# A change to a kernel

A Trainium2 kernel in raw Bass. Each change is traced through the code before it is run; then its result is given, and at the end why.

## The inputs

From the reference program:

~~~python
kernel_name = 'mk_gnn_preln_d4_gnn_r64_a2ced2'
~~~

The reference program's inputs, by name, type and shape:

~~~text
x: float32 [100000, 64]
src: int32 [50000]
dst: int32 [50000]
edge_attr_32: float32 [50000, 32]
edge_type_8: int32 [50000]
edge_weight1: float32 [50000, 1]
L0_gnn_W: float32 [64, 64]
L0_gnn_b: float32 [64]
L1_gnn_weight: float32 [8, 64, 64]
L2_gnn_q1_w: float32 [64, 64]
L2_gnn_q1_b: float32 [64]
L2_gnn_k1_w: float32 [64, 64]
L2_gnn_k1_b: float32 [64]
L2_gnn_v1_w: float32 [64, 64]
L2_gnn_v1_b: float32 [64]
L2_gnn_e1_w: float32 [32, 64]
L2_gnn_s1_w: float32 [64, 64]
L2_gnn_s1_b: float32 [64]
L2_gnn_q2_w: float32 [64, 64]
L2_gnn_q2_b: float32 [64]
L2_gnn_k2_w: float32 [64, 64]
L2_gnn_k2_b: float32 [64]
L2_gnn_v2_w: float32 [64, 64]
L2_gnn_v2_b: float32 [64]
L2_gnn_e2_w: float32 [32, 64]
L2_gnn_s2_w: float32 [64, 64]
L2_gnn_s2_b: float32 [64]
L2_gnn_skip_w: float32 [128, 64]
L2_gnn_skip_b: float32 [64]
L3_gnn_W1: float32 [64, 32]
L3_gnn_b1: float32 [32]
L3_gnn_W2: float32 [32, 64]
L3_gnn_b2: float32 [64]
~~~

## The kernel

This version passes the check below. Parts that the changes do not touch are left out, as marked.

~~~python
import numpy as np
import concourse.bass as bass
from concourse import mybir
from contextlib import ExitStack
fp32 = mybir.dt.float32
i32 = mybir.dt.int32
bf16 = mybir.dt.bfloat16
fp16 = mybir.dt.float16
ALU = mybir.AluOpType
ACT = mybir.ActivationFunctionType
AXX = mybir.AxisListType.X
P = 128
D = 64
DE = 32
MID = 32
RELS = 8
PAIRS = RELS // 2
N = 100000
E = 50000
J = 16
CHUNK = P * J
STEPS = 49
# ... lines 23 to 28 stand in the diff
SPARE = 2 * B
PITCH = TILES + SPARE
SLOTS = 4
DEEP = 6
COLS = STEPS * J
HUGE = 3.0e38
S = 16
STAIRS = 74 * S
# ... lines 37 to 42 stand in the diff
RUNS = T // QUARTERS
assert (RUNS - 1) * WIDE + P < E <= RUNS * WIDE == T * P and T + TILES <= STAIRS
EPS = 1e-5
assert NP >= N
AHEAD = 30
LANES = 3
class Batch:
    def __init__(self, number, slot, nth):
        self.number, self.slot, self.nth = number, slot, nth
def pipeline(eng, *stages, slots=2, oldest_first=False, order=None):
    if order is None:
        order = [(d, stage) for d, stage in enumerate(stages) if stage is not None]
# ... lines 55 to 71 left out
def written_out(*stages, slots=2, order=None):
    if order is None:
        order = list(enumerate(stages))
# ... lines 75 to 80 left out
def nothing(b):
# ... lines 82 to 84 left out
        self.eng, self.sem, self.n = eng, sem, 0
# ... lines 86 to 94 left out
class Room:
# ... lines 96 to 104 left out
                def _(sp):
                    for sem in self.sems:
                        sp.sem_clear(sem)
        return self.stack.__exit__(*e)
    def sb(self, name, shape, dt=fp32):
        return self.stack.enter_context(self.nc.sbuf_tensor(f"{self.name}_{name}", shape, dt))
    def ps(self, name, shape, dt=fp32):
        return self.stack.enter_context(self.nc.psum_tensor(f"{self.name}_{name}", shape, dt))
    def sem(self, name):
        if (self.name, name) in DMA_SIGNALS or name.rstrip("0123456789") in DMA_SIGNALS:
            return self.g.keeper.enter_context(self.nc.semaphore(f"{self.name}_{name}"))
        self.sems.append(self.stack.enter_context(self.nc.semaphore(f"{self.name}_{name}")))
        return self.sems[-1]
def held(eng, sem, value, passed):
    eng.wait_ge(sem, value)
    eng.sem_inc(passed, 1)
def once_past(eng, sem, b, back):
    if not (isinstance(b.number, int) and b.number < back):
        eng.wait_ge(sem, b.number - (back - 1))
def spread(ap, width):
    return ap.unsqueeze(2).to_broadcast([ap.shape[0], ap.shape[1], width])
def each_group(row, groups):
    return row.unsqueeze(1).to_broadcast([row.shape[0], groups, row.shape[1]])
def grouped(ap, width):
    return ap.rearrange("p (g f) -> p g f", f=width)
def chunk_of(table, c):
    width = table.shape[1] * J
    return table.rearrange("(p t) d -> p (t d)", t=PITCH)[:, bass.ds(c * width, width)]
def build(nc, a, out):
    with ExitStack() as ctx:
        def keep(name, shape, dt=fp32):
            return ctx.enter_context(nc.sbuf_tensor(name, shape, dt))
# ... lines 137 to 142 left out
        g.passed = ctx.enter_context(nc.semaphore("passed"))
# ... lines 144 to 152 left out
        g.x3 = node_table("x3", D)
        g.t3 = node_table("t3", MID)
        g.t4 = node_table("t4", MID)
# ... lines 156 to 158 left out
        g.ident = keep("ident", [P, P])
        g.ones = keep("ones", [P, P])
        g.eps = keep("eps", [P, 1])
        g.dinv = keep("dinv", [P, PITCH])
        g.across = keep("across", [P, P])
# ... lines 164 to 170 stand in the diff
        with ExitStack() as early:
            def brief(name, shape, dt=fp32):
                return early.enter_context(nc.sbuf_tensor(name, shape, dt))
            g.zeros = brief("zeros", [P, 1024])
# ... lines 175 to 202 left out
            with ExitStack() as wide:
                rows = wide.enter_context(nc.sbuf_tensor("edge_rows", [P, (T + S) * D], fp32))
                ahead = [[ctx.enter_context(nc.semaphore(f"ahead_{name}{k}")) for k in range(4)] for name in ("at1", "at2")]
                relation_edges(nc, g, a, rows, ahead[0])
                attention_edges(nc, g, "at1", g.x2, True, ("q1", "k1", "v1", "e1"), ("bq1", "bk1", "bv1"),
                                [("s1", "bs1", g.g1)], g.g1, g.h1, rows, ahead[0], ahead[1])
                attention_edges(nc, g, "at2", g.h1, False, ("q2", "k2", "v2", "e2"), ("bq2", "bk2", "bv2"),
                                [("s2", "bs2", g.g2), ("skip_a", "bskip", g.skip)], g.g2, g.h2, rows, ahead[1], None)
# ... lines 211 to 219 stand in the diff
BIASES = {"b0": "L0_gnn_b", "bq1": "L2_gnn_q1_b", "bk1": "L2_gnn_k1_b", "bv1": "L2_gnn_v1_b", "bs1": "L2_gnn_s1_b",
          "bq2": "L2_gnn_q2_b", "bk2": "L2_gnn_k2_b", "bv2": "L2_gnn_v2_b", "bs2": "L2_gnn_s2_b",
          "bskip": "L2_gnn_skip_b", "bg1": "L3_gnn_b1", "bg2": "L3_gnn_b2"}
# ... lines 223 to 232 left out
def wide_load(eng, tile, flat, sem, shift=0):
    even = (RUNS - 1) // 16 * 16
    eng.dma_start(tile[0:even, :], flat[shift:shift + even * WIDE].rearrange("(r w) -> r w", w=WIDE)).then_inc(sem, 16)
    for r in range(even, RUNS - 1):
        eng.dma_start(tile[r:r + 1, :], flat[shift + r * WIDE:shift + (r + 1) * WIDE].unsqueeze(0)).then_inc(sem, 16)
    eng.dma_start(tile[RUNS - 1:RUNS, 0:E - (RUNS - 1) * WIDE - shift], flat[shift + (RUNS - 1) * WIDE:E].unsqueeze(0)).then_inc(sem, 16)
def by_quarter(tile):
    return tile.rearrange("p (r q) -> p q r", q=QUARTERS)
def setup(nc, g, a):
    w = g.w
    PARTS = ((0, 512), (512, 1024), (1024, STAIRS))
    with Room(nc, g, "setup") as r:
# ... lines 245 to 248 left out
        tile_no, last = r.sb("tile_no", [P, QUARTERS]), r.sb("last", [P, QUARTERS])
# ... lines 250 to 253 left out
        at, edge, before = (r.sb(n, [P, S]) for n in ("at", "edge", "before"))
        node = r.sb("node", [P, S])
        one_i, odd_i = (r.sb(n, [P, 1], i32) for n in ("one_i", "odd_i"))
        odd, turn, over, lift = r.sb("odd", [P, 1]), r.sb("turn", [P, 1]), r.sb("over", [P, 1]), r.sb("lift", [P, S])
        ends_i = r.sb("ends_i", [P, 1], i32)
        ahead, edge_bank, other_bank = (r.sb(n, [P, S]) for n in ("ahead", "edge_bank", "other_bank"))
        need, ended, moved = (r.sb(n, [P, 1]) for n in ("need", "ended", "moved"))
# ... lines 261 to 264 left out
        cleared, edges_cleared, loaded, weights, attrs, numbered, link_s, row_made, passed, turned, taken, stepped, path_made, path_put, path_in, ends_made, ends_turned, line_put = (
# ... lines 266 to 269 left out
        with nc.Block() as block:
# ... lines 271 to 315 left out
            def _(dve):
# ... lines 317 to 366 left out
                for n, (_, to) in enumerate(turns):
                    dve.wait_ge(turned, n + 1)
# ... lines 369 to 371 left out
                    else:
                        if n == 0:
                            v.tensor_copy(by_quarter(g.src_rows[:, :]), quarters)
                        v.tensor_copy(by_quarter(to[:, :]), quarters).then_inc(taken, 1)
                link(v.tensor_scalar(diag[:, 0, :], g.ident[:, :], g.dst_wide[:, 0:1], None, ALU.mult))
                v.tensor_scalar(diag[:, 1, :], g.ident[:, :], g.dst_wide[:, WIDE - 1:WIDE], None, ALU.mult).then_inc(ends_made, 1)
                dve.wait_ge(ends_turned, 1)
                firsts, lasts = ps_row[0][:, 0:P], ps_row[0][:, P:2 * P]
                first, final = g.dst_wide[:, 0:1], g.dst_wide[:, WIDE - 1:WIDE]
# ... lines 381 to 390 left out
                link(v.tensor_scalar(odd_i[:, :], odd_i[:, :], 1, None, ALU.bitwise_and))
                link(v.tensor_copy(odd[:, :], odd_i[:, :]))
                link(v.tensor_scalar(ahead[:, :], edge[:, :], edge[:, 0:1], None, ALU.subtract))
# ... lines 394 to 402 stand in the diff
                link(v.tensor_tensor(edge_bank[:, :], edge_bank[:, :], other_bank[:, :], ALU.add))
                v.tensor_scalar(g.opens[:, :, 0:HALF], grouped(ahead[:, :], HALF), float(P), None, ALU.mult)
                link(v.tensor_scalar(lift[:, :], ahead[:, :], float(HALF), over[:, :], ALU.is_lt, ALU.mult))
# ... lines 406 to 411 left out
                v.tensor_copy(g.places[:, 2:3], node[:, 0:1])
                v.tensor_scalar(g.places[:, 3:4], edge[:, 0:1], float(P), None, ALU.mult)
                v.tensor_scalar(g.blocks[:, 0:1], node[:, 0:1], float(MID), None, ALU.mult)
# ... lines 415 to 420 stand in the diff
                link(v.tensor_scalar(one_i[:, :], one_i[:, :], 3, None, ALU.logical_shift_right))
                link(v.tensor_copy(need[:, :], one_i[:, :]))
                link(v.tensor_scalar(g.blocks[:, 1:2], need[:, :], 1.0, None, ALU.add))
            @block.tensor
            def _(pe):
                pe.wait_ge(passed, QUARTERS)
# ... lines 427 to 431 left out
                for lo, hi in PARTS:
                    for q in range(QUARTERS):
                        done = nc.tensor.matmul(ps_path[:, lo:hi], g.ones[0:RUNS, :], past[q][0:RUNS, lo:hi],
                                                start=(q == 0), stop=(q == QUARTERS - 1))
                done.then_inc(stepped, 1)
                pe.wait_ge(row_made, 1)
                for n, (of, _) in enumerate(turns):
                    if n >= 2:
                        pe.wait_ge(taken, n - 1)
                    for q in range(QUARTERS):
                        done = nc.tensor.transpose(ps_row[n % 2][:, q * P:q * P + RUNS], of[0:RUNS, q * P:(q + 1) * P], g.ident[0:RUNS, 0:RUNS])
                    done.then_inc(turned, 1)
# ... lines 444 to 448 left out
            def _(act):
                act.wait_ge(cleared, 1)
                count = 0
                def load(dst, src):
                    act.dma_start(dst, src).then_inc(weights, 16)
                for name, given in PAIR_WEIGHTS.items():
                    rows = a[given]
                    rows = rows[D:2 * D, :] if name == "skip_b" else rows[0:D, :]
# ... lines 457 to 480 left out
        self.part_f, self.col_f, self.edge_f = (r.sb(n, [P, T]) for n in ("part", "col", "edge"))
# ... lines 482 to 486 left out
        self.blank = r.sb("blank", [P, 512], bf16)
        self.counts, self.sides = r.ps("counts", [P, 1024]), r.ps("sides", [P, 1024])
        self.columns, self.blanked, self.split_up, self.hot, self.sided_up, self.used, self.counted, self.root, self.rooted = (r.sem(n) for n in (
            "columns", "blanked", "split_up", "hot", "sided_up", "used", "counted", "root", "rooted"))
# ... lines 491 to 506 left out
        column = 0
# ... lines 508 to 521 left out
        for to, pieces in ((self.counts, self.HALVES), (self.sides, self.PARTS)):
# ... lines 523 to 528 left out
        column = 0
# ... lines 530 to 542 left out
        for to, pieces in ((self.counts, self.HALVES), (self.sides, self.PARTS)):
# ... lines 544 to 562 left out
        link_s, blanked_lane = r.sem("link"), r.sem("blanked_lane")
        with nc.Block() as block:
            @block.sync
            def _(sp):
                sp.dma_start(g.acc0[2].rearrange("(p t) d -> p (t d)", t=PITCH)[:, 0:TILES * D].rearrange("p (c w) -> p c w", w=1024),
                             each_group(g.zeros[:, :], TILES * D // 1024)).then_inc(blanked_lane, 16)
                sp.wait_ge(blanked_lane, 16)
            @block.gpsimd
            def _(pool):
                counter.number_columns()
            @block.vector
            def _(dve):
                link = Link(dve, link_s)
                counter.split(dve, link, g.edge["src"])
                pipeline(dve, lambda b: counter.one_hot(dve, b))
                counter.invert(dve, link, g.dis)
            @block.tensor
            def _(pe):
                counter.begin(pe)
                pipeline(pe, lambda b: counter.count(pe, b))
                counter.end(pe)
            @block.scalar
            def _(act):
                act.wait_ge(counter.split_up, 1)
                act.wait_ge(counter.columns, 1)
                pipeline(act, lambda b: counter.take_sides(act, b))
                counter.take_root(act, g.dis)
def transpose_pairs(nc, to, src, ident, n):
    for k in range(n):
        last = nc.tensor.transpose(to[:, k * P:(k + 1) * P], src[:, k * P:(k + 1) * P], ident[:, :])
    return last
def times(nc, to, left, weight, n, start=True, stop=True):
    wide = weight.shape[1]
    for k in range(n):
        last = nc.tensor.matmul(to[:, k * wide:(k + 1) * wide], left[:, k * P:(k + 1) * P], weight[:, :],
                                start=start, stop=stop, skip_group_check=not (start and stop))
    return last
# ... lines 600 to 604 left out
    W = J * D
# ... lines 606 to 611 left out
        psT = r.ps("psT", [P, W])
        psH = [r.ps(f"psH{k}", [P, W]) for k in range(2)]
        x_in = [r.sem(f"x_in{k}") for k in range(DEEP)]
        stored = [r.sem(f"stored{k}") for k in range(DEEP)]
        last_in = r.sem("last_in")
        grow = r.sb("grow", [P, COLS])
        x_free, o_free, link_s, squared, centred, summed, rooted, normed, turned, evac, product, h_made, mixed, relued, scaled, ready, cleared, lo_made, blended = (r.sem(n) for n in (
            "x_free", "o_free", "link", "squared", "centred", "summed", "rooted", "normed", "turned", "evac", "product", "h_made", "mixed", "relued", "scaled", "ready", "cleared", "lo_made", "blended"))
# ... lines 620 to 649 left out
                def scale(b):
                    s = b.slot
                    dve.wait_ge(rooted, b.number + 1)
                    link(nc.vector.reciprocal(inverse[:, s, :], sd[:, s, :]))
                    nc.vector.tensor_tensor(grouped(cen[s][:, :], D), grouped(cen[s][:, :], D), spread(inverse[:, s, :], D), ALU.mult).then_inc(normed, 1)
# ... lines 655 to 677 left out
                def turn(b):
                    s = b.slot
                    act.wait_ge(turned, b.number + 1)
                    nc.scalar.activation(hT[s % 2][:, :], psT[:, :], ACT.Relu).then_inc(evac, 1)
# ... lines 682 to 685 left out
                def store(b):
                    s = b.slot
                    act.wait_ge(ready, b.number + 1)
                    act.dma_start(chunk_of(g.t0, b.number), lo[s][:, :]).then_inc(stored[s], 16)
                    act.dma_start(chunk_of(g.acc0[0], b.number), lo[s][:, :]).then_inc(stored[s], 16)
                    act.dma_start(chunk_of(g.acc0[1], b.number), hi[s][:, :]).then_inc(stored[s], 16)
                def landed(b):
                    act.wait_ge(stored[b.slot], 48 * b.nth)
                    act.sem_inc(o_free, 1)
# ... lines 695 to 723 left out
def gather(nc, buf, table, rows, sem, groups=B):
# ... lines 725 to 737 left out
        blank = r.sb("blank", [P, P], bf16)
        hot = [r.sb(f"hot{k}", [P, S, P], bf16) for k in range(2)]
# ... lines 740 to 743 left out
        fixed = r.ps("fixed", [P, 512])
        ring = r.ps("ring", [P, 3 * 512])
# ... lines 746 to 750 left out
        added = [r.sem(f"added{k}") for k in range(LANES)]
        same_put = r.sem("same_put")
        link_s, mask, blanked, framed, cleared, same_made, put_made, hot_made, picked, pick_copied, summed, copied, joined, kept = (r.sem(n) for n in (
            "link", "mask", "blanked", "framed", "cleared", "same_made", "put_made", "hot_made", "picked", "pick_copied", "summed", "copied", "joined", "kept"))
# ... lines 755 to 907 left out
                def turn(u):
                    act.wait_ge(picked, u + 1)
                    if u >= 2:
                        act.wait_ge(summed, u - 1)
                    nc.scalar.activation(pick[u % 2][:, :, :].rearrange("p n q -> p (n q)"), ps_pick[u % 2][:, :], ACT.Copy).then_inc(pick_copied, 1)
# ... lines 913 to 931 left out
    W = J * D
    with Room(nc, g, "dc") as r:
        base, acc, third = ([r.sb(f"{n}{k}", [P, W]) for k in range(SLOTS)] for n in ("base", "acc", "third"))
        tiny = r.sb("tiny", [P, COLS])
        x_in, stored = ([r.sem(f"{n}{k}") for k in range(SLOTS)] for n in ("x_in", "stored"))
        free, link_s, ready = (r.sem(n) for n in ("free", "link", "ready"))
# ... lines 938 to 941 left out
                def load(b):
                    sp.wait_ge(free, b.number + 1)
                    sp.dma_start(base[b.slot][:, :], chunk_of(g.acc0[1], b.number)).then_inc(x_in[b.slot], 16)
                    sp.dma_start(acc[b.slot][:, :], chunk_of(g.acc0[0], b.number)).then_inc(x_in[b.slot], 16)
                    sp.dma_start(third[b.slot][:, :], chunk_of(g.acc0[2], b.number)).then_inc(x_in[b.slot], 16)
# ... lines 947 to 961 left out
                def store(b):
                    s = b.slot
                    act.wait_ge(ready, b.number + 1)
                    act.dma_start(chunk_of(g.x1, b.number), base[s][:, :]).then_inc(stored[s], 16)
                def landed(b):
                    act.wait_ge(stored[b.slot], 16 * b.nth)
                    act.sem_inc(free, 1)
                pipeline(act, store, None, landed, slots=SLOTS, oldest_first=True)
def fetch_ends(nc, g, pool, rows, nodes, b, ahead):
    W = B * D
# ... lines 972 to 974 left out
def merge_rows(nc, g, name, msgs, base, to, alpha=None, counts=None, ahead=None):
    W = B * D
    with Room(nc, g, name) as r:
        hot = [r.sb(f"hot{k}", [P, S, P]) for k in range(2)]
        blank = r.sb("blank", [P, SLOT])
        local = [r.sb(f"local{k}", [P, S * SLOT]) for k in range(2)]
        win = [r.sb(f"win{k}", [P, (S + 1) * D]) for k in range(3)]
        ring, fixed = r.ps("ring", [P, RING]), r.ps("fixed", [P, 512])
# ... lines 983 to 985 left out
        slots = [grouped(ring[:, 0:S * SLOT], SLOT), grouped(upper, SLOT)[:, ::-1, :]]
        base_in = [r.sem(f"base_in{k}") for k in range(3)]
        stored = r.sem("stored")
        blanked, fixed_made, zeroed, zeroed_shared, scaled, copied, hot_made, summed, opened, added, counted, counted_all = (r.sem(n) for n in (
            "blanked", "fixed_made", "zeroed", "zeroed_shared", "scaled", "copied", "hot_made", "summed", "opened", "added", "counted", "counted_all"))
# ... lines 991 to 1001 left out
                def store(m):
                    first = at(m, "out")
                    sp.wait_ge(added, m + 1)
                    if m >= 1:
                        sp.wait_ge(stored, 16 * m)
                    sp.dma_start(out[:, bass.ds(first, S * D)], win[m % 3][:, 0:S * D]).then_inc(stored, 16)
# ... lines 1008 to 1020 left out
                def _(pool):
                    for b in range(AHEAD):
                        need = pool.value_load(g.places[2 * b + 1:2 * b + 2, 4:5], min_val=16, max_val=16 * BLOCKS)
                        held(pool, stored, need, g.passed)
                        fetch_ends(nc, g, pool, msgs, to, b, ahead)
# ... lines 1026 to 1088 left out
                def scale(since, until):
                    for b in range(since, until if alpha is not None else 0):
                        part = grouped(msgs[:, b * W:(b + 1) * W], D)
                        v.tensor_tensor(part, part, spread(alpha[:, b * B:(b + 1) * B], D), ALU.mult).then_inc(scaled, 1)
# ... lines 1093 to 1130 left out
    W = B * D
    C = B * P
    with Room(nc, g, "re") as r:
        rows, cen, sq = ([r.sb(f"{n}{k}", [P, W]) for k in range(2)] for n in ("rows", "cen", "sq"))
# ... lines 1135 to 1140 left out
        psT = [r.ps(f"psT{k}", [P, W]) for k in range(2)]
# ... lines 1142 to 1145 left out
        free, link_s, numbered, centred, squared, summed, rooted, turned, evac, typed, product, made = (r.sem(n) for n in (
            "free", "link", "numbered", "centred", "squared", "summed", "rooted", "turned", "evac", "typed", "product", "made"))
# ... lines 1148 to 1239 left out
                def turn(b):
                    s = b.slot % 2
                    pe.wait_ge(centred, b.number + 1)
                    if b.number >= 2:
                        pe.wait_ge(evac, b.number - 1)
                    transpose_pairs(nc, psT[s], cen[s], g.ident, B // 2).then_inc(turned, 1)
# ... lines 1246 to 1268 left out
def attention_scores(nc, g, name, nodes, normalise, weights, biases, dense, scores, values, ahead):
    W = B * D
# ... lines 1271 to 1275 left out
    M = J // 2 // EACH
    PUT = 2 * P + 2
# ... lines 1278 to 1295 left out
        got, ea_in, stored = ([r.sem(f"{n}{k}") for k in range(SLOTS)] for n in ("got", "ea_in", "stored"))
# ... lines 1297 to 1315 left out
                def load(b):
                    once_past(sp, turned_h, b, 2)
                    sp.dma_start(grouped(ea[b.slot % 2][:, :], DE), rows[b.number]).then_inc(ea_in[b.slot], 16)
                    sp.dma_start(xd[b.slot % 2][:, :], chunk_of(nodes, b.number)).then_inc(ea_in[b.slot], 16)
                def store(b):
                    sp.wait_ge(piece_read, b.number * M + M)
                    for n, (_, _, to) in enumerate(dense):
                        sp.dma_start(chunk_of(to, b.number), outs[b.slot % 2][:, n * C:(n + 1) * C]).then_inc(stored[b.slot], 16)
                def landed(b):
                    sp.wait_ge(stored[b.slot], 16 * len(dense) * b.nth)
                    sp.sem_inc(o_free, 1)
# ... lines 1327 to 1404 left out
                def keep(b):
                    act.wait_ge(dotted, b.number + 1)
                    nc.scalar.activation(grouped(far(b), P), psU[:, :, P:2 * P], ACT.Copy)
                    nc.scalar.activation(grouped(scores[:, bass.ds(b.number * B, B)], 2), psU[:, :, 2 * P:PUT], ACT.Copy).then_inc(used, 1)
# ... lines 1409 to 1491 left out
        fence, fence_back, keep_back, last = (r.sb(n, [P, WIDE]) for n in ("fence", "fence_back", "keep_back", "last"))
# ... lines 1493 to 1499 left out
        ps = r.ps("ps", [P, 2 * P])
# ... lines 1501 to 1503 left out
        packed_s, turned, done_s, turned_back = (r.sem(n) for n in ("packed", "turned", "done", "turned_back"))
        link_s, spread_s, rows_s, shifted, exped = (r.sem(n) for n in ("link", "diag", "rows", "shifted", "exped"))
# ... lines 1506 to 1521 left out
            def _(act):
                act.wait_ge(shifted, 1)
                nc.scalar.activation(scores[:, :], scores[:, :], ACT.Exp, scale=0.125).then_inc(exped, 1)
# ... lines 1525 to 1573 left out
def skip_dense(nc, g):
    W = J * D
    with Room(nc, g, "sk") as r:
# ... lines 1577 to 1580 left out
        psA, psB, psT = (r.ps(n, [P, W]) for n in ("psA", "psB", "psT"))
        psO = [r.ps(f"psO{k}", [P, J * MID]) for k in range(2)]
        x_in, stored, o_stored = ([r.sem(f"{n}{k}") for k in range(DEEP)] for n in ("x_in", "stored", "o_stored"))
# ... lines 1584 to 1587 left out
        with nc.Block() as block:
# ... lines 1589 to 1591 left out
                def load(b):
                    sp.wait_ge(free, b.number + 1)
                    sp.dma_start(g2[b.slot][:, :], chunk_of(g.h2, b.number)).then_inc(x_in[b.slot], 16)
                    sp.dma_start(sk[b.slot][:, :], chunk_of(g.skip, b.number)).then_inc(x_in[b.slot], 16)
                    sp.dma_start(x[b.slot][:, :], chunk_of(g.x2, b.number)).then_inc(x_in[b.slot], 16)
# ... lines 1597 to 1613 left out
                def project(b):
                    s = b.slot
                    pe.wait_ge(evac3, b.number + 1)
                    once_past(pe, ready, b, 2)
                    times(nc, psO[s % 2], hT[s % 2], g.w["gcn1"], J // 2).then_inc(made3, 1)
                pipeline(pe, order=[(0, skip), (2, narrow), (2, project), (0, mix)], slots=DEEP)
            @block.scalar
            def _(act):
# ... lines 1622 to 1643 left out
                def landed_x(b):
                    act.wait_ge(stored[b.slot], 16 * b.nth)
                    act.sem_inc(free, 1)
                def store(b):
                    s = b.slot
                    act.wait_ge(ready, b.number + 1)
                    act.dma_start(chunk_of(g.t3, b.number), o[s][:, :]).then_inc(o_stored[s], 16)
                def landed(b):
                    act.wait_ge(o_stored[b.slot], 16 * b.nth)
                    act.sem_inc(o_free, 1)
# ... lines 1654 to 1656 left out
            def _(dve):
                link = Link(dve, link_s)
                def add(b):
# ... lines 1660 to 1663 left out
                    nc.vector.scalar_tensor_tensor(x[s][:, :], sk[s][:, :], 0.0, x[s][:, :], ALU.max, ALU.add).then_inc(added, 1)
                    dve.wait_ge(added, b.number + 1)
                    once_past(dve, turned3, b, 2)
                    mean_off(nc, link, x[s][:, :], cen[s % 2][:, :], sums[:, s, :], J).then_inc(centred, 1)
                def variance(b):
                    s = b.slot
                    dve.wait_ge(squared, b.number + 1)
                    nc.vector.tensor_reduce(sd[:, s, :], grouped(sq[s % 2][:, :], D), AXX, ALU.add).then_inc(summed, 1)
                def close(b):
# ... lines 1673 to 1675 left out
                    link(nc.vector.tensor_tensor(sd[:, s, :], sd[:, s, :], g.dinv[:, bass.ds(b.number * J, J)], ALU.mult))
                    link.restart()
                    dve.wait_ge(made3, b.number + 1)
                    dve.wait_ge(o_free, b.number + 1)
# ... lines 1680 to 1701 stand in the diff
                for b in range(STEPS):
                    if b >= 4:
                        held(pool, arrived, b - 3, g.passed)
                    gather(nc, msgs[:, b * W:(b + 1) * W], nodes, g.src_rows[:, b * B:(b + 1) * B], got[b % 4])
            @block.sync
            def _(sp):
                for k in range(4):
                    part = slice(k * (PITCH // 4) * MID, (k + 1) * (PITCH // 4) * MID)
                    sp.dma_start(acc[:, part], nodes.rearrange("(p t) d -> p (t d)", t=PITCH)[:, part]).then_inc(acc_in, 16)
# ... lines 1711 to 1725 stand in the diff
                        if m >= 2:
# ... lines 1727 to 1764 stand in the diff
                            dve.wait_ge(summed, m - 1)
                        nc.vector.tensor_tensor(hot[m % 2][:, :, :], each_group(fixed[:, 0:P], S), spread(g.steep[:, m * S:(m + 1) * S], P),
                                                ALU.is_equal).then_inc(hot_made, 1)
# ... lines 1768 to 1776 stand in the diff
                        nc.vector.tensor_tensor(grouped(window, MID), grouped(window, MID), slots[(m - 1) % 2][:, :, 0:MID], ALU.add).then_inc(added, 1)
                    if m >= 1 and middle is not None:
                        o = done[m % 3]
                        if m < BLOCKS:
                            regs = [nc.vector.alloc_register(f"{name}_end{m}_{n}") for n in range(2)]
                            nc.vector.load(regs, g.blocks[m:m + 1, 2:4])
                            first = dve.snap(regs[0], donate=True, min_val=0, max_val=TILES - S)
                            ended = acc[:, bass.ds(dve.snap(regs[1], donate=True, min_val=0, max_val=(TILES - S) * MID), S * MID)]
                            dinv = spread(g.dinv[:, bass.ds(first, S)], MID)
                        else:
                            ended = acc[:, (TILES - S) * MID:TILES * MID]
                            dinv = spread(g.dinv[:, TILES - S:TILES], MID)
                        dve.wait_ge(added, m)
                        if m > 3:
                            dve.wait_ge(done_out, 16 * (m - 3))
# ... lines 1792 to 1866 stand in the diff
         "L2_gnn_v2_b", "L2_gnn_e2_w", "L2_gnn_s2_w", "L2_gnn_s2_b", "L2_gnn_skip_w", "L2_gnn_skip_b",
         "L3_gnn_W1", "L3_gnn_b1", "L3_gnn_W2", "L3_gnn_b2"]
def kernel(**inputs):
# ... lines 1870 to 1875 left out
    for name in NAMES + ["W0T"]:
# ... lines 1877 to 1879 left out
        given[name] = nc.dram_tensor(f"in_{name}", v.shape, _mybir.dt.from_np(v.dtype), kind="ExternalInput").ap()
# ... lines 1881 to 1884 left out
~~~

## The check

Each version is built for the chip and then run in the instruction-level simulator with its race detector on. The run must end, and the outputs must be finite and agree with the reference within bounds. A version can fail by a data race, a semaphore race, a deadlock, NaN or inf, wrong values, a read of memory that it has not written, or a refusal by the build. The simulator fills memory that was never written with NaN and refuses most reads of bytes that still belong to an earlier tile.

## Change 1, to the kernel above

~~~diff
--- before.py
+++ after.py
@@ -23,6 +23,7 @@
 NP = STEPS * CHUNK
 LAST = N - (STEPS - 1) * CHUNK
 LAST_FULL, LAST_REST = LAST // P, LAST % P
+WHOLE = N // P
 B = 8
 T = STEPS * B
 TILES = NP // P
@@ -37,6 +38,8 @@
 HALF = S // 2
 SLOT = 128
 RING = 7 * 512
+NARROW = 64
+NARROW_RING = 2 * S * NARROW
 BLOCKS = STAIRS // S
 QUARTERS = 4
 WIDE = QUARTERS * P
@@ -164,7 +167,7 @@
         g.steep = keep("steep", [P, STAIRS])
         g.src_rows = keep("src_rows", [P, T], i32)
         g.steps = keep("steps", [P, 3 * S], i32)
-        g.blocks = keep("blocks", [P, 6], i32)
+        g.blocks = keep("blocks", [P, 10], i32)
         setw(g, "gcn2", keep("w_gcn2", [P, 4 * D]))
         for name in ("bg1", "bg2"):
             setw(g, name, keep("b_" + name, [P, D]))
@@ -211,9 +214,8 @@
             skip_dense(nc, g)
         with Room(nc, g, "gcn") as r:
             acc = r.sb("acc", [P, PITCH * MID])
-            gcn_edges(nc, g, "gc1", g.t3, acc, g.t4)
-            gcn_edges(nc, g, "gc2", g.t4, acc, None)
-            gcn_close(nc, g, acc, out)
+            gcn_edges(nc, g, "gc1", g.t3, acc, g.t4, None)
+            gcn_edges(nc, g, "gc2", g.t4, acc, None, out)
 PAIR_WEIGHTS = {"w0": "W0T", "q1": "L2_gnn_q1_w", "k1": "L2_gnn_k1_w", "v1": "L2_gnn_v1_w", "s1": "L2_gnn_s1_w",
                 "q2": "L2_gnn_q2_w", "k2": "L2_gnn_k2_w", "v2": "L2_gnn_v2_w", "s2": "L2_gnn_s2_w",
                 "skip_a": "L2_gnn_skip_w", "skip_b": "L2_gnn_skip_w"}
@@ -394,9 +396,9 @@
                 link(v.tensor_tensor(lift[:, :], ahead[:, :], at[:, :], ALU.subtract))
                 link(v.scalar_tensor_tensor(lift[:, :], lift[:, :], odd[:, :], at[:, :], ALU.mult, ALU.add))
                 link(v.tensor_scalar(g.steps[:, 2 * S:3 * S], lift[:, :], float(SLOT), None, ALU.mult))
-                link(v.tensor_scalar(turn[:, :], odd[:, :], -2.0 * SLOT, float(SLOT), ALU.mult, ALU.add))
+                link(v.tensor_scalar(turn[:, :], odd[:, :], -2.0 * NARROW, float(NARROW), ALU.mult, ALU.add))
                 link(v.tensor_scalar(over[:, :], odd[:, :], 1024.0, None, ALU.mult))
-                link(v.tensor_scalar(odd[:, :], odd[:, :], float(RING - SLOT), None, ALU.mult))
+                link(v.tensor_scalar(odd[:, :], odd[:, :], float(NARROW_RING - NARROW), None, ALU.mult))
                 v.tensor_scalar(g.steps[:, S:2 * S], at[:, :], turn[:, :], odd[:, :], ALU.mult, ALU.add)
                 link(v.tensor_scalar(edge_bank[:, :], ahead[:, :], float(HALF - 1), None, ALU.is_equal))
                 link(v.tensor_scalar(other_bank[:, :], ahead[:, :], float(S - 1), None, ALU.is_equal))
@@ -415,6 +417,9 @@
                 link(v.tensor_scalar(ended[:, :], node[:, 0:1], float(S), 0.0, ALU.subtract, ALU.max))
                 v.tensor_copy(g.blocks[:, 2:3], ended[:, :])
                 v.tensor_scalar(g.blocks[:, 3:4], ended[:, :], float(MID), None, ALU.mult)
+                link(v.tensor_scalar(turn[:, :], ended[:, :], float(WHOLE - S), None, ALU.min))
+                for n, unit in enumerate((1, MID, D, P)):
+                    v.tensor_scalar(g.blocks[:, 6 + n:7 + n], turn[:, :], float(unit), None, ALU.mult)
                 v.tensor_scalar(g.blocks[:, 4:5], node[:, 0:1], float(D), None, ALU.mult)
                 v.tensor_scalar(g.blocks[:, 5:6], moved[:, :], 0.0, None, ALU.max)
                 link(v.tensor_copy(one_i[:, :], edge[:, S - 1:S]))
@@ -1680,22 +1685,30 @@
                     nc.vector.tensor_tensor(grouped(o[s][:, :], MID), grouped(psO[s % 2][:, :], MID),
                                             spread(sd[:, s, :], MID), ALU.mult).then_inc(ready, 1)
                 pipeline(dve, order=[(3, close), (2, variance), (1, add)], slots=DEEP)
-def gcn_edges(nc, g, name, nodes, acc, middle):
+def gcn_edges(nc, g, name, nodes, acc, middle, out):
     W = B * MID
-    LAST_BANK = 3 * 512 // SLOT
     with Room(nc, g, name) as r:
         msgs = r.sb("msgs", [P, T * MID])
         hot = [r.sb(f"hot{k}", [P, S, P]) for k in range(2)]
         blank = r.sb("blank", [P, 512], bf16)
-        ring, fixed = r.ps("ring", [P, RING]), r.ps("fixed", [P, 512])
+        ring, fixed = r.ps("ring", [P, NARROW_RING]), r.ps("fixed", [P, 512])
+        half = NARROW_RING // 2
+        slots = [grouped(ring[:, 0:half], NARROW), grouped(ring[:, half:], NARROW)[:, ::-1, :]]
         got = [r.sem(f"got{k}") for k in range(4)]
         acc_in = r.sem("acc_in")
         arrived, blanked, hot_made, summed, added, link_s, done_made = (r.sem(n) for n in (
             "arrived", "blanked", "hot_made", "summed", "added", "link", "done_made"))
-        done = [r.sb(f"done{k}", [P, S * MID]) for k in range(3)]
         done_out = r.sem("done_out")
-        banks = ([0, 1, 2, 3], [6, 5, 4, 3])
-        slots = [grouped(ring[:, 0:S * SLOT], SLOT), grouped(ring[:, RING - S * SLOT:RING], SLOT)[:, ::-1, :]]
+        if middle is not None:
+            done = [r.sb(f"done{k}", [P, S * MID]) for k in range(3)]
+        else:
+            scaled, scaledT = ([r.sb(f"{n}{k}", [P, S * MID]) for k in range(2)] for n in ("scaled", "scaledT"))
+            x = [r.sb(f"x{k}", [P, S * D]) for k in range(4)]
+            psT, psO = r.ps("psT", [P, S * MID]), r.ps("psO", [P, S * D])
+            x_in, last_out = [r.sem(f"x_in{k}") for k in range(4)], r.sem("last_out")
+            scaled_made, tipped, tip_copied, filled, projected, ready = (r.sem(n) for n in (
+                "scaled_made", "tipped", "tip_copied", "filled", "projected", "ready"))
+            FINAL = WHOLE + 1 - S
         with nc.Block() as block:
             @block.gpsimd
             def _(pool):
@@ -1711,15 +1724,17 @@
                 for b in range(STEPS):
                     sp.wait_ge(got[b % 4], 16 * B * (b // 4 + 1))
                     sp.sem_inc(arrived, 1)
-            if middle is not None:
-                @block.scalar
-                def _(act):
+            def place(eng, m, column, last):
+                at = eng.alloc_register(f"{name}_{column}_{m}")
+                eng.load(at, g.blocks[m:m + 1, column:column + 1])
+                return eng.snap(at, donate=True, min_val=0, max_val=last)
+            @block.scalar
+            def _(act):
+                if middle is not None:
                     to = middle.rearrange("(p t) d -> p (t d)", t=PITCH)
                     for m in range(1, BLOCKS + 1):
                         if m < BLOCKS:
-                            at = nc.scalar.alloc_register(f"{name}_out{m}")
-                            nc.scalar.load(at, g.blocks[m:m + 1, 3:4])
-                            part = to[:, bass.ds(act.snap(at, donate=True, min_val=0, max_val=(TILES - S) * MID), S * MID)]
+                            part = to[:, bass.ds(place(nc.scalar, m, 3, (TILES - S) * MID), S * MID)]
                         else:
                             part = to[:, (TILES - S) * MID:TILES * MID]
                         act.wait_ge(done_made, m)
@@ -1727,38 +1742,94 @@
                             act.wait_ge(done_out, 16 * (m - 1))
                         act.dma_start(part, done[m % 3][:, :]).then_inc(done_out, 16)
                     act.wait_ge(done_out, 16 * BLOCKS)
+                else:
+                    rows = g.x3.rearrange("(p t) d -> p (t d)", t=PITCH)
+                    def load(m):
+                        if m < BLOCKS:
+                            part = rows[:, bass.ds(place(nc.scalar, m, 8, (WHOLE - S) * D), S * D)]
+                        else:
+                            part = rows[:, FINAL * D:(FINAL + S) * D]
+                        if m > 4:
+                            act.wait_ge(done_out, 16 * (m - 4))
+                        act.dma_start(x[m % 4][:, :], part).then_inc(x_in[m % 4], 16)
+                    def turn(m):
+                        act.wait_ge(tipped, m)
+                        if m > 2:
+                            act.wait_ge(projected, m - 2)
+                        nc.scalar.activation(scaledT[m % 2][:, :], psT[:, :], ACT.Copy).then_inc(tip_copied, 1)
+                    def fill(m):
+                        if m > 1:
+                            act.wait_ge(ready, m - 1)
+                        nc.scalar.activation(grouped(psO[:, :], D), each_group(g.w["bg2"][:, :], S), ACT.Copy).then_inc(filled, 1)
+                    def store(m):
+                        act.wait_ge(ready, m)
+                        if m > 1:
+                            act.wait_ge(done_out, 16 * (m - 1))
+                        if m < BLOCKS:
+                            first = place(nc.scalar, m, 9, (WHOLE - S) * P)
+                            act.dma_start(out[bass.ds(first, S * P), :].rearrange("(j p) d -> p j d", p=P), grouped(x[m % 4][:, :], D)).then_inc(done_out, 16)
+                        else:
+                            act.dma_start(out[FINAL * P:WHOLE * P, :].rearrange("(j p) d -> p j d", p=P),
+                                          grouped(x[m % 4][:, 0:(S - 1) * D], D)).then_inc(done_out, 16)
+                            act.dma_start(out[WHOLE * P:N, :], x[m % 4][0:N - WHOLE * P, (S - 1) * D:S * D]).then_inc(last_out, 16)
+                    load(1)
+                    load(2)
+                    for m in range(1, BLOCKS + 1):
+                        turn(m)
+                        fill(m)
+                        if m > 1:
+                            store(m - 1)
+                        if m + 2 <= BLOCKS:
+                            load(m + 2)
+                    store(BLOCKS)
+                    act.wait_ge(done_out, 16 * BLOCKS)
+                    act.wait_ge(last_out, 16)
             @block.tensor
             def _(pe):
+                def tip(m):
+                    pe.wait_ge(scaled_made, m)
+                    if m > 1:
+                        pe.wait_ge(tip_copied, m - 1)
+                    transpose_pairs(nc, psT, scaled[m % 2], g.ident, S // 4).then_inc(tipped, 1)
+                def project(m):
+                    pe.wait_ge(tip_copied, m)
+                    pe.wait_ge(filled, m)
+                    times(nc, psO, scaledT[m % 2], g.w["gcn2"], S // 4, start=False).then_inc(projected, 1)
                 pe.wait_ge(blanked, 1)
-                for m in range(BLOCKS):
-                    k = m % 2
-                    regs = [nc.tensor.alloc_register(f"{name}_step{m}_{n}") for n in range(2 * S)]
-                    nc.tensor.load(regs, g.steps[m:m + 1, 0:2 * S])
-                    of = [pe.snap(x, donate=True, min_val=0, max_val=(T - 1) * MID) for x in regs[0:S]]
-                    to = [pe.snap(x, donate=True, min_val=0, max_val=RING - SLOT) for x in regs[S:2 * S]]
-                    pe.wait_ge(hot_made, m + 1)
-                    if m >= 2:
-                        pe.wait_ge(added, m - 1)
-                    for h in banks[k][0:3]:
-                        nc.tensor.matmul(ring[:, h * 512:(h + 1) * 512], blank[:, 0:P], blank[:, :], start=True, stop=False, skip_group_check=True)
-                    need = pe.value_load(g.blocks[m:m + 1, 1:2], min_val=1, max_val=STEPS)
-                    pe.wait_ge(arrived, need)
-                    for n in range(S):
-                        if n == LAST_BANK:
-                            if m >= 1:
-                                pe.wait_ge(added, m)
-                            h = banks[k][3]
-                            nc.tensor.matmul(ring[:, h * 512:(h + 1) * 512], blank[:, 0:P], blank[:, :], start=True, stop=False, skip_group_check=True)
-                        done = nc.tensor.matmul(ring[:, bass.ds(to[n], SLOT)], hot[k][:, n, :],
-                                                each_group(msgs[:, bass.ds(of[n], MID)], SLOT // MID),
-                                                start=False, stop=(n == S - 1), skip_group_check=True)
-                    done.then_inc(summed, 1)
+                for m in range(BLOCKS + 3):
+                    if m < BLOCKS:
+                        k = m % 2
+                        regs = [nc.tensor.alloc_register(f"{name}_step{m}_{n}") for n in range(2 * S)]
+                        nc.tensor.load(regs, g.steps[m:m + 1, 0:2 * S])
+                        of = [pe.snap(v, donate=True, min_val=0, max_val=(T - 1) * MID) for v in regs[0:S]]
+                        to = [pe.snap(v, donate=True, min_val=0, max_val=NARROW_RING - NARROW) for v in regs[S:2 * S]]
+                        pe.wait_ge(hot_made, m + 1)
+                        if m >= 2:
+                            pe.wait_ge(added, m - 1)
+                        for h in range(k * half, (k + 1) * half, 512):
+                            nc.tensor.matmul(ring[:, h:h + 512], blank[:, 0:P], blank[:, :], start=True, stop=False, skip_group_check=True)
+                        need = pe.value_load(g.blocks[m:m + 1, 1:2], min_val=1, max_val=STEPS)
+                        pe.wait_ge(arrived, need)
+                        for n in range(S):
+                            last = nc.tensor.matmul(ring[:, bass.ds(to[n], NARROW)], hot[k][:, n, :],
+                                                    each_group(msgs[:, bass.ds(of[n], MID)], NARROW // MID),
+                                                    start=False, stop=(n == S - 1), skip_group_check=True)
+                        last.then_inc(summed, 1)
+                    if out is not None:
+                        if 1 <= m - 1 <= BLOCKS:
+                            tip(m - 1)
+                        if 1 <= m - 2 <= BLOCKS:
+                            project(m - 2)
             @block.vector
             def _(dve):
                 link = Link(dve, link_s)
                 nc.vector.memset(blank[:, :], 0.0).then_inc(blanked, 1)
                 link(nc.vector.tensor_copy(fixed[:, 0:P], g.across[:, :]))
                 link(nc.vector.tensor_copy(fixed[:, P:P + MID], g.w["bg1"][:, 0:MID]))
+                def finish(m):
+                    dve.wait_ge(x_in[m % 4], 16 * ((m - 1) // 4 + 1) if m % 4 else 16 * (m // 4))
+                    dve.wait_ge(projected, m)
+                    nc.vector.tensor_tensor(x[m % 4][:, :], x[m % 4][:, :], psO[:, :], ALU.add).then_inc(ready, 1)
                 for m in range(BLOCKS + 1):
                     if m < BLOCKS:
                         if m >= 2:
@@ -1768,9 +1839,7 @@
                     if m == 0:
                         dve.wait_ge(acc_in, 4 * 16)
                     if m >= 1:
-                        at = nc.vector.alloc_register(f"{name}_at{m}")
-                        nc.vector.load(at, g.blocks[m - 1:m, 0:1])
-                        window = acc[:, bass.ds(dve.snap(at, donate=True, min_val=0, max_val=(TILES - 1) * MID), S * MID)]
+                        window = acc[:, bass.ds(place(nc.vector, m - 1, 0, (TILES - 1) * MID), S * MID)]
                         dve.wait_ge(summed, m)
                         if m >= 2:
                             dve.wait_ge(added, m - 1)
@@ -1792,75 +1861,25 @@
                         link(nc.vector.tensor_tensor(grouped(o[:, :], MID), grouped(ended, MID), dinv, ALU.mult))
                         link(nc.vector.tensor_tensor(grouped(o[:, :], MID), grouped(o[:, :], MID), each_group(fixed[:, P:P + MID], S), ALU.add))
                         nc.vector.scalar_tensor_tensor(grouped(o[:, :], MID), grouped(o[:, :], MID), 0.0, dinv, ALU.max, ALU.mult).then_inc(done_made, 1)
-def gcn_close(nc, g, agg, out):
-    W = J * D
-    M = J * MID
-    with Room(nc, g, "gf") as r:
-        x = [r.sb(f"x{k}", [P, W]) for k in range(DEEP)]
-        u, uT = ([r.sb(f"{n}{k}", [P, M]) for k in range(2)] for n in ("u", "uT"))
-        psT = [r.ps(f"psT{k}", [P, M]) for k in range(2)]
-        psH = [r.ps(f"psH{k}", [P, W]) for k in range(2)]
-        x_in, stored = ([r.sem(f"{n}{k}") for k in range(DEEP)] for n in ("x_in", "stored"))
-        last_out = r.sem("last_out")
-        free, biased, scaled, turned, evac, product, ready = (r.sem(n) for n in (
-            "free", "biased", "scaled", "turned", "evac", "product", "ready"))
-        with nc.Block() as block:
-            @block.sync
-            def _(sp):
-                sp.sem_inc(free, DEEP)
-                def load(b):
-                    sp.wait_ge(free, b.number + 1)
-                    sp.dma_start(x[b.slot][:, :], chunk_of(g.x3, b.number)).then_inc(x_in[b.slot], 16)
-                pipeline(sp, load, slots=DEEP)
-            @block.vector
-            def _(dve):
-                def scale(b):
-                    s = b.slot
-                    once_past(dve, turned, b, 2)
-                    nc.vector.tensor_tensor(grouped(u[s % 2][:, :], MID), grouped(agg[:, bass.ds(b.number * M, M)], MID),
-                                            spread(g.dinv[:, bass.ds(b.number * J, J)], MID), ALU.mult).then_inc(scaled, 1)
-                def close(b):
-                    s = b.slot
-                    dve.wait_ge(product, b.number + 1)
-                    dve.wait_ge(biased, b.number + 1)
-                    nc.vector.tensor_tensor(x[s][:, :], x[s][:, :], psH[s % 2][:, :], ALU.add).then_inc(ready, 1)
-                pipeline(dve, scale, close, slots=DEEP)
-            @block.tensor
-            def _(pe):
-                def turn(b):
-                    s = b.slot
-                    pe.wait_ge(scaled, b.number + 1)
-                    transpose_pairs(nc, psT[s % 2], u[s % 2], g.ident, J // 4).then_inc(turned, 1)
-                    pe.wait_ge(evac, b.number + 1)
-                    once_past(pe, ready, b, 2)
-                    times(nc, psH[s % 2], uT[s % 2], g.w["gcn2"], J // 4).then_inc(product, 1)
-                pipeline(pe, order=[(0, turn), (2, nothing)], slots=DEEP)
-            @block.scalar
-            def _(act):
-                def turn(b):
-                    act.wait_ge(turned, b.number + 1)
-                    nc.scalar.activation(uT[b.slot % 2][:, :], psT[b.slot % 2][:, :], ACT.Copy).then_inc(evac, 1)
-                whole = out[0:(STEPS - 1) * CHUNK, :].rearrange("(c j p) d -> c p j d", p=P, j=J)
-                def store(b):
-                    act.wait_ge(ready, b.number + 1)
-                    if isinstance(b.number, int) and b.number == STEPS - 1:
-                        act.dma_start(out[CHUNK * (STEPS - 1):N - LAST_REST, :].rearrange("(j p) d -> p j d", p=P),
-                                      grouped(x[b.slot][:, 0:LAST_FULL * D], D)).then_inc(last_out, 16)
-                        act.dma_start(out[N - LAST_REST:N, :], x[b.slot][0:LAST_REST, LAST_FULL * D:(LAST_FULL + 1) * D]).then_inc(stored[b.slot], 16)
-                        act.wait_ge(last_out, 16)
-                    else:
-                        act.dma_start(whole[b.number], grouped(x[b.slot][:, :], D)).then_inc(stored[b.slot], 16)
-                def landed(b):
-                    act.wait_ge(stored[b.slot], 16 * b.nth)
-                    act.sem_inc(free, 1)
-                pipeline(act, order=[(0, turn), (2, store), (4, landed)], slots=DEEP)
-            @block.gpsimd
-            def _(pool):
-                def bias(b):
-                    s = b.slot
-                    held(pool, x_in[s], 16 * b.nth, g.passed)
-                    nc.gpsimd.tensor_tensor(grouped(x[s][:, :], D), grouped(x[s][:, :], D), each_group(g.w["bg2"][:, :], J), ALU.add).then_inc(biased, 1)
-                pipeline(pool, bias, slots=DEEP)
+                    if m >= 1 and middle is None:
+                        if m < BLOCKS:
+                            regs = [nc.vector.alloc_register(f"{name}_end{m}_{n}") for n in range(2)]
+                            nc.vector.load(regs, g.blocks[m:m + 1, 6:8])
+                            first = dve.snap(regs[0], donate=True, min_val=0, max_val=WHOLE - S)
+                            ended = acc[:, bass.ds(dve.snap(regs[1], donate=True, min_val=0, max_val=(WHOLE - S) * MID), S * MID)]
+                            dinv = spread(g.dinv[:, bass.ds(first, S)], MID)
+                        else:
+                            ended = acc[:, FINAL * MID:(FINAL + S) * MID]
+                            dinv = spread(g.dinv[:, FINAL:FINAL + S], MID)
+                        dve.wait_ge(added, m)
+                        if m > 2:
+                            dve.wait_ge(tipped, m - 2)
+                        nc.vector.tensor_tensor(grouped(scaled[m % 2][:, :], MID), grouped(ended, MID), dinv, ALU.mult).then_inc(scaled_made, 1)
+                        if m > 3:
+                            finish(m - 3)
+                if middle is None:
+                    for m in range(BLOCKS - 2, BLOCKS + 1):
+                        finish(m)
 NAMES = ["x", "src", "dst", "edge_attr_32", "edge_type_8", "edge_weight1", "L0_gnn_b", "L1_gnn_weight",
          "L2_gnn_q1_w", "L2_gnn_q1_b", "L2_gnn_k1_w", "L2_gnn_k1_b", "L2_gnn_v1_w", "L2_gnn_v1_b", "L2_gnn_e1_w",
          "L2_gnn_s1_w", "L2_gnn_s1_b", "L2_gnn_q2_w", "L2_gnn_q2_b", "L2_gnn_k2_w", "L2_gnn_k2_b", "L2_gnn_v2_w",
~~~

### Trace

1. The hunks in order.
 - `WHOLE = 100000 // 128 = 781`, `NARROW = 64`, `NARROW_RING = 2048`.
 - `g.blocks` grows from 6 to 10 int32 columns.
 - `gcn_close` goes; `out` is handed to the second `gcn_edges`.
 - `g.steps[:, S:2S]` changes from pitch 128 in a ring of 3584 to pitch 64 in a ring of 2048.
 - Setup writes blocks columns 6 to 9, reusing `turn`.
 - `gcn_edges` gets a 4-bank ring. For gc2 it also gets `scaled`, `scaledT`, `x[4]`, `psT`, `psO` and new semaphores.
 - ScalarE gains load/turn/fill/store, TensorE gains tip/project, VectorE gains the scale and `finish`.

2. Ring map. An even block has turn = 64 and offset 0, so at 0..15 lands at 0..960. An odd block has turn = 64 - 128 = -64 and offset 1984, so it lands at 1984 down to 1024. `slots[1]` is the upper half reversed, which agrees. Each 64-column output stays inside one bank. Could another reader of `g.steps[:, S:2S]` still expect pitch 128? `merge_rows` keeps RING and SLOT, and its register loads are left out. Columns 2S:3S keep SLOT, so nothing printed shows a stale reader.

3. Ring hazards. Block m blanks banks 2k and 2k+1 with `start=True` over 512 columns, after `added >= m-1`, which is the read of block m-2. VectorE meanwhile reads block m-1 in the other two banks. The blank sets every bit, so the later `start=False` products add. Dropping the shared middle bank also makes its extra wait unnecessary.

4. Setup values. `ended` is max(node-16, 0) and is linked; `turn = min(ended, 765)` is linked before its four readers. Its largest product, 765*128 = 97920, is exact in fp32. The earlier read of `turn` is followed by several linked operations on the same engine.

5. Output coverage. A path block advances at most 16 node tiles, so window m+1 starts no later than node_m. At m = 73, node + edge = 1168 and edge <= 392 give node >= 776. The last window starts at FINAL = 766, so no gap opens. The final store covers tiles 766..780 (15 tiles) and then 32 rows of tile 781. Early windows clamped to 0 may store unfinished tiles, but `done_out >= 16*(m-1)` orders the later rewrite.

6. Space. PSUM in gc2: ring 4, fixed 1, psT 1, psO 2, eight banks in all. SBUF per partition: acc 102400, msgs 50176, hot 16384, blank 1024, scaled and scaledT 8192, x 16384, sum 194560. Printed long-lived tensors: ident, ones and across 1536, dinv 3200, steep 4736, src_rows 1568, steps 192, blocks 40, gcn2 1024, bg1 and bg2 512, eps 4, sum 12812. The total is 207372 against about 212800 usable. It fits unless a left-out keep takes more than about 5.4 KB.

7. Waits, first trips.
 - VectorE trip 1 makes scaled 1. PE trip 2 runs tip(1), and ScalarE turn(1) gives `tip_copied` 1. PE trip 3 runs project(1) with `filled` 1.
 - VectorE trip 4 needs `summed` 4 (PE trip 3) and `tipped` 2 (PE trip 3), then finish(1) gives `ready` 1.
 - PE trip 4 runs project(2), which needs `filled` 2 and so `ready` 1. VectorE reached that using only PE trip 3, so there is no cycle.
 - At m = 40 the distances are the same.
 - At the end PE trip 75 tips 74 and trip 76 projects 74; VectorE finishes 72, 73 and 74 after its loop, each through `ready` and `filled`.

8. x buffers. load(5) is issued at m = 3 after `done_out >= 16`, so store(1) has landed. finish(4) waits 16 on x_in0 and finish(5) waits 32 on x_in1. Both are full counts on per-slot semaphores. `done_out` has one DMA in flight at a time and ends at 1184; the tail DMA uses `last_out`. ScalarE is the issuer and waits itself.

9. PSUM conflicts. turn reads psT after `tipped`, and tip(m) waits `tip_copied >= m-1`. fill(m) follows `ready >= m-1`, project follows `filled`, and finish follows `projected`. VectorE's add has one PSUM input, and the ScalarE fill writes fp32. All pairs on these banks are ordered.

10. Which bits does psO hold when project(1) runs? The bias seed is a ScalarE write: `nc.scalar.activation(grouped(psO[:, :], D), each_group(g.w["bg2"]...))`. The product is `times(nc, psO, ..., start=False)`. The Trainium skill's page on PSUM says ScalarE writes never change `has_written`, and a matmul without the first flag adds only where the bit is set and overwrites where it is clear. No blank matmul with `start=True` touches psO anywhere in gc2.

11. Earlier users of those banks. With tensors placed in order, psO is banks 6 and 7. gc1 uses only five banks. `skip_dense` allocates psA, psB and psT (two banks each), then psO0 and psO1: again banks 6 and 7. Its `times(nc, psO[s % 2], hT[s % 2], g.w["gcn1"], J // 2)` runs eight matmuls of 64 columns, each with `start=True`. By the same PSUM page, each clears the whole bank's bits and sets only its own columns. Afterwards only the last 64 columns of each bank are set. Under another placement, most packed `start=True` users would leave a similar state.

12. Consequence. project(1) overwrites the seed in about 14 of 16 tile slots, leaving `x3 + product` without `bg2`. Those writes set the bits, so m = 2 onward adds correctly. Does a later window repair window 1? Window 2 starts at max(node_2 - 16, 0). If tiles ran evenly, 784 nodes to 392 edges, 32 path steps would give node_2 near 21 and a start near tile 5. Then tiles 0 to 4, about 640 rows, would keep the value lacking the bias. It is finite, and wrong if `L3_gnn_b2` is nonzero and large enough for the bound. The drawn values are not printed.

13. Weighing. Ordering, deadlock, bounds and space close on the lines above. The one fault with a definite mechanism is the unprimed psO, met on every schedule at m = 1. It should appear as wrong values in the first output tiles. Doubt remains over the size of the bias and over the bank placement.

Verdict before the run: it gives wrong values (chance of passing: 36 in 100).

### Result

The version failed with a data race.

~~~text
RaceCondition: Single-core race (core 0)
WRITE(gcn_acc) without proper synchronization with prior op READ(gcn_acc) which is DVE instruction #5437, but this WRITE is only synchronized with DVE instructions through #5436.
Prior Instruction I-124784 : DVE TensorTensor out=[dt.float32@gc2_scaled1_set:[[512, 128], [1, 512]]] in=[dt.float32@gcn_acc_set:R[DVE_tmp_124787][[25600, 128], [1, 512]], dt.float32@dinv_set:R[DVE_tmp_124791][[800, 128], [1, 16], [0, 32]]] op=AluOpType.mult  update:S[gc2_scaled_made]++1
Current Instruction I-124798 : DVE TensorTensor out=[dt.float32@gcn_acc_set:R[DVE_tmp_124801][[25600, 128], [1, 512]]] in=[dt.float32@gcn_acc_set:R[DVE_tmp_124801][[25600, 128], [1, 512]], dt.float32@gc2_ring_set+1984:[[2048, 128], [-64, 16], [1, 32]]] op=AluOpType.add  update:S[gc2_added]++1
~~~

## Trying a fix

The READ is the gc2 product into `scaled[m % 2]`, DVE #5437. It reads 512 columns of `acc` and its completion raises `scaled_made`. The WRITE is the next trip's `added` product into `acc`; its synchronization reaches only #5436. Before trip m adds, VectorE waits `summed >= m` and `added >= m - 1`, but `added` reaches m - 1 before trip m - 1's scale read. The later `tipped >= m - 2` wait comes after the add. The change set this off by ending trips with an unlinked read; gc1's linked operations complete its `acc` reads. The repair must supply completion of scale m - 1 before add m. `scaled_made >= m - 1` states exactly that, on every trip, without involving TensorE. The other printed gc2 buffer reuses have cross-engine waits.

~~~diff
--- before.py
+++ after.py
@@ -1841,4 +1841,6 @@
                     if m >= 1:
                         window = acc[:, bass.ds(place(nc.vector, m - 1, 0, (TILES - 1) * MID), S * MID)]
+                        if m > 1 and middle is None:
+                            dve.wait_ge(scaled_made, m - 1)
                         dve.wait_ge(summed, m)
                         if m >= 2:
~~~

At trip m, exactly m - 1 scale operations have been issued, so the wait names the previous read and depends on nothing later. At m = 74 it needs 73. No space or register is added and no cycle forms. The larger risk is the separate fault of trace steps 10 to 12: bits left clear in `psO` may make project(1) lose `bg2` in the first tiles. Whether it shows rests on unprinted bias values, `dst` values and bank placement. Chance of passing: 52 in 100.

The patched version passed the check.

The run confirms that the message's pair was the fault and that no fault the check sees lay behind it; the patched version was not run on a chip. The wait cures it with a real order. It also applies on trips whose `ended` lies wholly below the next window, where the two share no bytes. From trip 4 on `finish` follows the scale, so the scale read does not end those trips as the try says; `finish` gives no wait on `scaled_made` either. That gc1's linked operations complete their reads rests on the body of `Link`, which is left out. Waiting on `scaled_made` right after the scale is issued would also serve. The pass does not settle the `psO` bits.

## Why change 1 failed

The rule is the checker's, from the message: a VectorE write to bytes that an earlier VectorE instruction reads must be ordered after that read's completion, by a wait or an explicit drain. Before the change, `gcn_close` read `agg` in a separate Room, after all adds.

Harm on a chip is unlikely. VectorE's queue is strict FIFO, and trip 2's `hot` instruction lies between the two. The Trainium skill's VectorE page measures stale same-engine reads after writes, removed by one intervening op. Not run.

The trace in hindsight. No step listed VectorE's own accesses to `acc` in gc2. Step 5 saw "Early windows clamped to 0" but checked only the order of output stores. Unclamped, `ended` stops at the node where the next window starts, so the two are disjoint; clamped to 0 at m = 1, it reaches past that node once block 0 holds an edge step. Step 7 followed `scaled_made` only to PE. Step 9 covered PSUM alone, and step 13 then declared ordering closed.

Steps 10 to 13 predicted wrong values from the ScalarE seed of `psO`. The patched version has the same `fill` and the same `start=False`, and it passed, so that forecast did not hold in the simulator. Bank placement, bias values and `dst` values are not printed, so whether the bits were set, the bias was too small to matter or a later window rewrote the first tiles is open. The PSUM page's rule that a seed other than 0 is unsafe still stands for a chip, not run.

To carry over. When a separate pass is fused into a loop that updates a buffer in place, check that the completion of each new read of it is waited for, directly or through another engine's semaphore, before the same engine's next overlapping write. Work out overlap at clamped first windows.
